# Order of the LSTM work items where skip 3 hands over to skip 4, and the steps at which the output part sums are added

A Trainium2 kernel in raw Bass, reviewed for correctness before it was run.

## The reference

~~~python
import numpy as np
import jax
import jax.numpy as jnp
def _softmax(x, axis=-1):
    return jax.nn.softmax(x, axis=axis)
def _gelu(x):
    return jax.nn.gelu(x, approximate=True)
def _silu(x):
    return jax.nn.silu(x)
def _sigmoid(x):
    return jax.nn.sigmoid(x)
def _layernorm(x, axis=-1, eps=1e-05):
    m = jnp.mean(x, axis=axis, keepdims=True)
    v = jnp.var(x, axis=axis, keepdims=True)
    return (x - m) / jnp.sqrt(v + eps)
def _scatter_add(tgt, idx, src, axis=0):
    return tgt.at[idx].add(src)
def _segment_sum(src, seg, n):
    return jax.ops.segment_sum(src, seg, n)
kernel_name = 'mk_adj_preln_d2_adj_r2_fe60d5'
def setup_inputs(seed: int=0):
    np.random.seed(seed)
    _w = jnp.asarray
    def _rec_inputs():
        import jax
        import jax.numpy as jnp
        _gk = jax.random.key(seed)
        x = -0.0005207 + 1.001 * jax.random.normal(jax.random.fold_in(_gk, 1), (64, 128, 128), jnp.float32)
        _w = (1.0 + jnp.arange(128, dtype=jnp.float32)) ** (-0.5)
        _w = _w / _w.mean()
        _pij = jnp.clip(0.03125 * _w[:, None] * _w[None, :], 0.0, 1.0)
        _a = jax.random.uniform(jax.random.fold_in(_gk, 2), (128, 128)) < _pij
        _a = jnp.logical_or(_a, jnp.eye(128, dtype=bool))
        _af = _a.astype(jnp.float32)
        adj = _af
        return (x, adj)
    x, adj = _rec_inputs()
    def _L0_gnn_setup():
        import jax, jax.numpy as jnp
        import numpy as np
        B, N, IN_DIM, OUT_DIM, H = (2, 2048, 128, 128, 4)
        HEAD_DIM = OUT_DIM // H
        EDGE_P = 0.01
        key = jax.random.key(seed)
        k1, k2, k3 = jax.random.split(key, 3)
        h = jax.random.normal(k1, (B, N, IN_DIM), dtype=jnp.float32)
        W = jax.random.normal(k2, (IN_DIM, 3 * OUT_DIM), dtype=jnp.float32) / np.sqrt(IN_DIM)
        adj = (jax.random.uniform(k3, (N, N)) < EDGE_P).astype(jnp.float32)
        adj = jnp.maximum(adj, jnp.eye(N, dtype=jnp.float32))
        return {'h': h, 'W': W, 'adj': adj}
    _L0_gnn_all = _L0_gnn_setup()
    _L0_gnn_in = {k: v for k, v in _L0_gnn_all.items() if k in ('W',)}
    del _L0_gnn_all
    def _L1_gnn_setup():
        import jax, jax.numpy as jnp
        import numpy as np
        B, T, D, H = (64, 1024, 128, 128)
        MAX_SKIP = 4
        def _lstm_last(Wih, Whh, bih, bhh, xs):
            N, _, Hd = xs.shape
            bias = bih + bhh
            def step(carry, x_t):
                h, c = carry
                g = x_t @ Wih.T + h @ Whh.T + bias
                i, f, gg, o = jnp.split(g, 4, axis=-1)
                c = jax.nn.sigmoid(f) * c + jax.nn.sigmoid(i) * jnp.tanh(gg)
                h = jax.nn.sigmoid(o) * jnp.tanh(c)
                return ((h, c), None)
            init = (jnp.zeros((N, Hd), xs.dtype), jnp.zeros((N, Hd), xs.dtype))
            (h_last, _), _ = jax.lax.scan(step, init, jnp.swapaxes(xs, 0, 1))
            return h_last
        key = jax.random.key(seed)
        ks = jax.random.split(key, 8)
        s = 0.05
        x = jax.random.normal(ks[0], (B, T, D), jnp.float32)
        adj = jax.random.uniform(ks[1], (T, T), jnp.float32) / T
        Wg0 = jax.random.normal(ks[2], (D, H), jnp.float32) * s
        bg0 = jnp.zeros((H,), jnp.float32)
        Wg1 = jax.random.normal(ks[3], (H, H), jnp.float32) * s
        bg1 = jnp.zeros((H,), jnp.float32)
        Wih = jax.random.normal(ks[4], (MAX_SKIP, 4 * H, H), jnp.float32) * s
        Whh = jax.random.normal(ks[5], (MAX_SKIP, 4 * H, H), jnp.float32) * s
        bih = jax.random.normal(ks[6], (MAX_SKIP, 4 * H), jnp.float32) * s
        bhh = jax.random.normal(ks[7], (MAX_SKIP, 4 * H), jnp.float32) * s
        return dict(x=x, adj=adj, Wg0=Wg0, bg0=bg0, Wg1=Wg1, bg1=bg1, Wih=Wih, Whh=Whh, bih=bih, bhh=bhh)
    _L1_gnn_all = _L1_gnn_setup()
    _L1_gnn_in = {k: v for k, v in _L1_gnn_all.items() if k in ('Wg0', 'bg0', 'Wg1', 'bg1', 'Wih', 'Whh', 'bih', 'bhh')}
    del _L1_gnn_all
    return {'x': x, 'adj': adj, 'L0_gnn_W': _L0_gnn_in['W'], 'L1_gnn_Wg0': _L1_gnn_in['Wg0'], 'L1_gnn_bg0': _L1_gnn_in['bg0'], 'L1_gnn_Wg1': _L1_gnn_in['Wg1'], 'L1_gnn_bg1': _L1_gnn_in['bg1'], 'L1_gnn_Wih': _L1_gnn_in['Wih'], 'L1_gnn_Whh': _L1_gnn_in['Whh'], 'L1_gnn_bih': _L1_gnn_in['bih'], 'L1_gnn_bhh': _L1_gnn_in['bhh']}
def reference(x, adj, L0_gnn_W, L1_gnn_Wg0, L1_gnn_bg0, L1_gnn_Wg1, L1_gnn_bg1, L1_gnn_Wih, L1_gnn_Whh, L1_gnn_bih, L1_gnn_bhh):
    import jax
    import jax.numpy as jnp
    def _L0_gnn_ref(h, W, adj):
        import jax, jax.numpy as jnp
        import numpy as np
        B, N, IN_DIM, OUT_DIM, H = (2, 2048, 128, 128, 4)
        HEAD_DIM = OUT_DIM // H
        EDGE_P = 0.01
        Bn, Nn, _ = h.shape
        qkv = h @ W
        qkv = qkv.reshape(Bn, Nn, 3, H, HEAD_DIM).transpose(2, 0, 3, 1, 4)
        q, k, v = (qkv[0], qkv[1], qkv[2])
        mask = jnp.where(adj == 0, -jnp.inf, 0.0)
        scores = jnp.einsum('bhid,bhjd->bhij', q, k) / np.sqrt(HEAD_DIM) + mask
        attn = jax.nn.softmax(scores, axis=-1)
        out = jnp.einsum('bhij,bhjd->bhid', attn, v)
        return out.transpose(0, 2, 1, 3).reshape(Bn, Nn, OUT_DIM)
    def _L1_gnn_ref(x, adj, Wg0, bg0, Wg1, bg1, Wih, Whh, bih, bhh):
        import jax, jax.numpy as jnp
        import numpy as np
        B, T, D, H = (64, 1024, 128, 128)
        MAX_SKIP = 4
        def _lstm_last(Wih, Whh, bih, bhh, xs):
            N, _, Hd = xs.shape
            bias = bih + bhh
            def step(carry, x_t):
                h, c = carry
                g = x_t @ Wih.T + h @ Whh.T + bias
                i, f, gg, o = jnp.split(g, 4, axis=-1)
                c = jax.nn.sigmoid(f) * c + jax.nn.sigmoid(i) * jnp.tanh(gg)
                h = jax.nn.sigmoid(o) * jnp.tanh(c)
                return ((h, c), None)
            init = (jnp.zeros((N, Hd), xs.dtype), jnp.zeros((N, Hd), xs.dtype))
            (h_last, _), _ = jax.lax.scan(step, init, jnp.swapaxes(xs, 0, 1))
            return h_last
        h = jax.nn.relu(jnp.einsum('ts,bsh->bth', adj, x @ Wg0 + bg0))
        h = jax.nn.relu(jnp.einsum('ts,bsh->bth', adj, h @ Wg1 + bg1))
        Bv, Tv, Hd = h.shape
        for p in range(1, MAX_SKIP + 1):
            nw = Tv // p
            wins = h[:, :nw * p, :].reshape(Bv * nw, p, Hd)
            last = _lstm_last(Wih[p - 1], Whh[p - 1], bih[p - 1], bhh[p - 1], wins)
            idx = jnp.arange(nw) * p + (p - 1)
            h = h.at[:, idx, :].set(last.reshape(Bv, nw, Hd))
        return h
    h = jnp.maximum(_layernorm(x, axis=-1), 0.0)
    x = x + _L0_gnn_ref(h, L0_gnn_W, adj)
    h = jnp.maximum(_layernorm(x, axis=-1), 0.0)
    x = x + _L1_gnn_ref(h, adj, L1_gnn_Wg0, L1_gnn_bg0, L1_gnn_Wg1, L1_gnn_bg1, L1_gnn_Wih, L1_gnn_Whh, L1_gnn_bih, L1_gnn_bhh)
    return x
_drawn_inputs = setup_inputs
def setup_inputs(seed=0):
    import zlib
    import numpy as np
    out = dict(_drawn_inputs(seed))
    spreads = {'L1_gnn_bg0': (0.0, 0.1), 'L1_gnn_bg1': (0.0, 0.446)}
    factors = {'L1_gnn_Whh': 8.0, 'L1_gnn_bih': 3.384, 'L1_gnn_bhh': 3.408}
    for name, (base, spread) in spreads.items():
        noise = np.random.default_rng([zlib.crc32(name.encode()), seed]).standard_normal(out[name].shape)
        drawn = base * np.exp(spread * noise) if base else spread * noise
        out[name] = jnp.asarray(drawn.astype(out[name].dtype))
    for name, factor in factors.items():
        out[name] = (out[name] * factor).astype(out[name].dtype)
    return out
~~~

## The kernel before

This version passed the check below.

Parts that the change does not touch are left out, as marked.

~~~python
from contextlib import ExitStack
import concourse.bass as bass
from concourse import mybir
F32 = mybir.dt.float32
F32R = mybir.dt.float32r
BF16 = mybir.dt.bfloat16
ALU = mybir.AluOpType
ACT = mybir.ActivationFunctionType
AX_X = mybir.AxisListType.X
ds = bass.ds
LN_EPS = 1e-5
MASKED = -1e30
BANK = 512
MAX_SKIP = 4
def gnn_block(
    nc: bass.Bass,
    x: bass.AP,
    adj: bass.AP,
    W_qkv: bass.AP,
    Wg0: bass.AP,
    bg0: bass.AP,
    Wg1: bass.AP,
    bg1: bass.AP,
    Wih: bass.AP,
    Whh: bass.AP,
    bih: bass.AP,
    bhh: bass.AP,
    out: bass.AP,
):
    B, N, D = x.shape
    P = 128
    assert N == P and D == P
    HEADS = 4
    HD = D // HEADS
    SCALE = float(HD) ** -0.5
    GB = BANK // N
    GROUPS = B // GB
    GT = GB * N
    GATES = 4
    OUT = "out"
    BATCHES = {1: 4, 2: 8, 3: 8, 4: 16}
    CHUNKS = {p: B // cb for p, cb in BATCHES.items()}
    LOOPED = {2: 2, 3: 2, 4: 0}
    SLOTS = {1: 3, 2: 4, 3: 6, 4: 4}
    def slots_of(p, t, chunk):
        if p == 1:
            return 2, 2
        if p in (2, 3):
            return 2 * t + (t + chunk) % 2, 2 * (t - 1) + (t - 1 + chunk) % 2
        return chunk % SLOTS[p], chunk % SLOTS[p]
    def width(p):
        return BATCHES[p] * (N // p)
    class Item:
        def __init__(self, p, t, chunk, n, par, buf, slots, later, steps, splits, needs, ahead, waits):
            self.splits = splits
            self.follows, self.reuse = 0, 0
            self.needs, self.ahead = needs, ahead
            self.waits = waits
            self.p, self.t, self.chunk, self.n = p, t, chunk, n
            self.par = par
            self.buf = buf
            self.slots = slots
            self.later, self.steps = later, steps
        def moved(self, rounds, items):
            later = sum(1 for i in items if i.t != 0)
            return Item(self.p, self.t, self.chunk + rounds * 2, self.n + rounds * len(items),
                        self.par, self.buf, self.slots, self.later + rounds * later, self.steps + rounds * len(items),
                        self.splits + rounds * len(items),
                        self.needs + rounds * self.ahead, self.ahead, self.waits)
    segments = []
    number = later_steps = steps_before = splits_before = 0
    done_at, all_made = {}, []
    def is_final(it):
        return it.p == MAX_SKIP and it.t == it.p - 1
    def made(p, t, chunk):
        nonlocal number, later_steps, steps_before, splits_before
        if t == OUT:
            needs = 0
        elif t:
            needs = done_at[p, t - 1, chunk]
        elif p > 1:
            ratio = BATCHES[p] // BATCHES[p - 1]
            if p == 2:
                needs = done_at.get((1, 0, CHUNKS[1] - 1), 0) if chunk % 2 == (CHUNKS[2] - 1) % 2 else 0
            else:
                needs = done_at[p - 1, p - 2, ratio * chunk + ratio - 1]
        else:
            needs = 0
        it = Item(p, t, chunk, number, number % 2 if number >= AHEAD else 0, steps_before % 2,
                  t != OUT and slots_of(p, t, chunk), later_steps, steps_before, splits_before, needs, 0, needs > 0)
        it.follows = int(bool(all_made) and all_made[-1].t == OUT)
        if len(all_made) > 1 and all_made[-2].t == OUT:
            it.reuse = (all_made[-2].chunk + 1) * (BATCHES[p] // BATCHES[1])
        all_made.append(it)
        if t != OUT and not is_final(it):
            done_at[p, t, chunk] = splits_before + 1
            splits_before += 1
        number += 1
        later_steps += t not in (0, OUT)
        steps_before += t != OUT
        return it
    def straight(p, t, chunk):
        segments.append((1, [made(p, t, chunk)]))
    AHEAD = 3
    for p in range(2, MAX_SKIP + 1):
        d, last_diagonal = 0, CHUNKS[p] + p - 2
        while d <= last_diagonal:
            if LOOPED[p] and d == CHUNKS[p] - 2 * LOOPED[p]:
                here = [(t, d + e - t) for e in range(2) for t in range(p)]
                assert len(here) % 2 == 0
                rounds = [[made(p, t, c + 2 * r) for t, c in here] for r in range(LOOPED[p])]
                for m, it in enumerate(rounds[0]):
                    it.ahead = rounds[1][m].needs - it.needs
                    assert all(it.needs + r * it.ahead >= rounds[r][m].needs for r in range(LOOPED[p]))
                    assert all(it.needs + r * it.ahead < rounds[r][m].splits for r in range(LOOPED[p]))
                segments.append((LOOPED[p], rounds[0]))
                d += 2 * LOOPED[p]
                continue
            for t in range(p):
                if d == last_diagonal and p < MAX_SKIP:
                    break
                if 0 <= d - t < CHUNKS[p]:
                    straight(p, t, d - t)
                    if p == MAX_SKIP and CHUNKS[p] <= d < last_diagonal and d - t == CHUNKS[p] - 1:
                        straight(p, OUT, d - CHUNKS[p])
                    if d == 0 and p > 2:
                        straight(p - 1, p - 2, CHUNKS[p - 1] - 1)
                    if number == AHEAD + 1:
                        straight(1, 0, CHUNKS[1] - 1)
            d += 1
    for chunk in range(CHUNKS[MAX_SKIP] - 2, CHUNKS[MAX_SKIP]):
        straight(MAX_SKIP, OUT, chunk)
    early = [items[0] for rounds, items in segments[:AHEAD]]
    assert all(rounds == 1 for rounds, items in segments[:AHEAD])
    def banks_free(it, j):
        return it.steps * 4 + (j + 1 if it in early else j - 3 + 4 * it.follows)
    def gates_read(it, j):
        return it.steps * 4 + (4 + j)
    def walk(eng, visit):
        prev = early[-1]
        for rounds, items in segments[AHEAD:]:
            if rounds == 1:
                for it in items:
                    visit(it, prev)
                    prev = it
                continue
            assert prev.p == items[-1].p and prev.t == items[-1].t and prev.n + 1 == items[0].n
            with eng.Fori(0, rounds) as r:
                back = items[-1].moved(-1, items).moved(r, items)
                for it in items:
                    it = it.moved(r, items)
                    visit(it, back)
                    back = it
            prev = items[-1].moved(rounds - 1, items)
        visit(None, prev)
    with ExitStack() as ctx:
        def sb(name, shape, dt=F32):
            return ctx.enter_context(nc.sbuf_tensor(name, shape, dt))
        def sem(name):
            return ctx.enter_context(nc.semaphore(name))
        X = sb("X", [P, B, D])
        H_hi = sb("H_hi", [P, B * N], F32R)
        H_lo = sb("H_lo", [P, B * N], F32R)
        W_hi = sb("W_hi", [P, 2, MAX_SKIP, GATES * P], F32R)
        W_lo = sb("W_lo", [P, 2, MAX_SKIP, GATES * P], F32R)
        ident = sb("ident", [P, P])
        ident_bf = sb("ident_bf", [P, P], BF16)
        mask = sb("mask", [P, N], BF16)
        adj_sb = sb("adj_sb", [P, N])
        adjT = sb("adjT", [P, N])
        wv = sb("wv", [P, D])
        wqk_hi = sb("wqk_hi", [P, 2 * D], F32R)
        wqk_lo = sb("wqk_lo", [P, 2 * D], F32R)
        wg = sb("wg", [P, 2, D])
        PART = 32
        ROWS = 3 * PART
        bg_rows = sb("bg_rows", [ROWS, 2, D])
        bg_parts = sb("bg_parts", [ROWS, 2, D], F32R)
        sums_parts = sb("sums_parts", [ROWS, N], F32R)
        ones_f = sb("ones_f", [P, ROWS])
        bias_rows = sb("bias_rows", [2 * MAX_SKIP * GATES, P])
        bias_2 = sb("bias_2", [P, 2 * MAX_SKIP * GATES])
        bias = sb("bias", [P, MAX_SKIP * GATES])
        half_bias = sb("half_bias", [P, GATES])
        stats = sb("stats", [P, 2, GB, 6])
        mv = sb("mv", [P, 2, GB, 2])
        veps = sb("veps", [P, 2, GB])
        rstd = sb("rstd", [P, 2, GB])
        minus_half = sb("minus_half", [P, GB])
        pause = sb("pause", [P, 1])
        released = sb("released", [P, 2])
        rmax = sb("rmax", [P, HEADS * GB])
        rec = sb("rec", [P, GB * HEADS])
        STATE = max(SLOTS[p] * width(p) for p in range(1, MAX_SKIP + 1))
        S_hi = sb("S_hi", [P, STATE], F32R)
        S_lo = sb("S_lo", [P, STATE], F32R)
        V = 2 * GB * HEADS * (HD + 1)
        ARENA = 26 * GT
        arena = sb("arena", [P, ARENA])
        at = [0]
        def take(n):
            v = arena[:, at[0]:at[0] + n]
            at[0] += n
            return v
        tokens_first = lambda: take(GT).rearrange("p (b d) -> p b d", b=GB)
        xn = tokens_first()
        hT = take(GT)
        hT_hi = S_hi[:, 0:2 * GT].rearrange("p (s n) -> p s n", s=2)
        hT_lo = S_lo[:, 0:2 * GT].rearrange("p (s n) -> p s n", s=2)
        qT, kT, att = take(GT), take(GT), take(GT)
        v_sb = take(V).rearrange("p (s b h d) -> p s b h d", s=2, b=GB, h=HEADS)
        prob = take(HEADS * GT)
        wqk_raw = prob[:, 0:2 * D]
        probT = take(HEADS * GT).rearrange("p (h n) -> p h n", h=HEADS)
        at[0] = attention_end = 16 * GT
        xn2 = tokens_first()
        hn2 = xn2.rearrange("p b d -> p (b d)")
        h1, u2T = take(GT), take(GT)
        act_i, act_g, act_o, u1T = take(GT), take(GT), take(GT), take(GT)
        assert at[0] <= ARENA
        C = MAX_SKIP * GATES
        wst = [X[:, B - 2 * C:B - C, :], X[:, B - C:B, :]]
        EARLY = (B - 2 * C) // GB
        at[0] = 0
        pair = lambda: take(2 * BANK).rearrange("p (s n) -> p s n", s=2)
        sig_i, tanh_g, sig_f, sig_o, ig, tanh_c, h_f = (pair() for _ in range(7))
        assert at[0] + 2 * width(2) == attention_end
        cell = take(STATE)
        OUT_GROUPS = BATCHES[MAX_SKIP] // GB
        HALF = OUT_GROUPS // 2
        h_sums = take(2 * OUT_GROUPS * GT).rearrange("p (s g n) -> p s g n", s=2, g=OUT_GROUPS)
        assert at[0] <= ARENA
        def last_tokens(T):
            p = MAX_SKIP
            v = T.rearrange("k g (n b) -> k g n b", b=GB)
            return v.rearrange("k g (w q) b -> k g w q b", q=p)[:, :, :, p - 1, :]
        ps = ctx.enter_context(nc.psum_tensor("ps", [P, 8, BANK], F32))
        psS = ps[:, 0:HEADS, :]
        psA = ps[:, 6, :]
        psB = ps[:, 7, :]
        psQ = ps[:, 4, :]
        psK = ps[:, 5, :]
        psX = {True: psK, False: psB}
        psO = ps[:, 4:6, :]
        def psW(m):
            return ps[:, m, :] if m < MAX_SKIP else (psA, psQ, psB, psA)[m - MAX_SKIP]
        x_loaded = sem("x_loaded")
        w_loaded = sem("w_loaded")
        wg_loaded = sem("wg_loaded")
        wih_loaded = sem("wih_loaded")
        whh_loaded = sem("whh_loaded")
        bg_loaded = sem("bg_loaded")
        ones_set = sem("ones_set")
        bg_zeroed = sem("bg_zeroed")
        sums_done = sem("sums_done")
        sums_hi = sem("sums_hi")
        sums_ready = sem("sums_ready")
        parts_hi = sem("parts_hi")
        bg_ready = sem("bg_ready")
        consts = sem("consts")
        pool_chain = sem("pool_chain")
        wT_done = sem("wT_done")
        w_hi_done = sem("w_hi_done")
        w_lo_done = sem("w_lo_done")
        adjT_done = sem("adjT_done")
        prep_done = sem("prep_done")
        bias_ready = sem("bias_ready")
# ... lines 268 to 346 left out
        class Step:
            def __init__(self, k, at=None):
# ... lines 349 to 353 left out
                self.prep = at < 2
                self.weights = range(at * MAX_SKIP, (at + 1) * MAX_SKIP)
        def pipeline(eng, iteration):
            iteration(Step(0))
# ... lines 358 to 366 left out
        def _(sp):
# ... lines 368 to 380 left out
            with sp.Fori(2, EARLY) as g:
                sp.wait_ge(x_loaded, g * 16)
                load(g)
            sp.wait_ge(wT_done, 2 * MAX_SKIP)
            with sp.Fori(EARLY, GROUPS) as g:
                sp.wait_ge(x_loaded, g * 16)
# ... lines 387 to 398 left out
        def _(pool):
# ... lines 400 to 429 left out
            def visit(it, prev):
                if it and it.t != 0 and it.t != OUT:
                    w = width(it.p)
                    pool.wait_ge(gate_acts, gates_read(it, 2))
# ... lines 434 to 440 left out
        def _(act):
# ... lines 442 to 468 left out
            def gates(it, prev):
                w = width(it.p)
                for j, (gate, func, to) in enumerate(((0, ACT.Sigmoid, sig_i), (2, ACT.Tanh, tanh_g),
                                                      (1, ACT.Sigmoid, sig_f), (3, ACT.Sigmoid, sig_o))):
                    if it.t == 0 and gate == 1:
                        continue
                    if j == 0:
# ... lines 476 to 480 left out
                    a_.activation(to[:, it.buf, 0:w], ps[:, 4 * it.par + j, 0:w], func, bias=bias[:, col:col + 1])\
                        .then_inc(gate_acts, 2 if it.t == 0 and j == 1 else 1)
                    if j == 0 and prev and prev.t != OUT:
                        tanh(prev)
            def visit(it, prev):
                if it and it.t != OUT:
                    gates(it, prev)
                    return
# ... lines 489 to 494 left out
            def read_weight(m):
                read(W_hi[:, m // MAX_SKIP, m % MAX_SKIP, :], psW(m), wT_done, m + 1, w_hi_done)
            act.wait_ge(w_loaded, 16 * 5)
            a_.activation(wqk_hi[:], wqk_raw, ACT.Copy).then_inc(wqk_hi_ready, 1)
# ... lines 499 to 523 left out
            def fill(s):
# ... lines 525 to 527 left out
                read(kT[:], psK, k_done, k + 1, k_ready)
                if not s.mid:
                    read_weight(2)
                    read_weight(3)
# ... lines 532 to 595 left out
        def _(pe):
# ... lines 597 to 626 left out
            def graph_linear_2(g, first):
                def bias():
                    pe.wait_ge(u2T_ready, g + 1)
                    if not first:
                        pe.wait_ge(first_acts, g * 3)
                    mm(by_token(psB), bg_parts[:, 1, :], sums_parts[:].unsqueeze(2).to_broadcast([ROWS, N, GB]),
# ... lines 633 to 639 left out
            def first_gate(s, m, gate):
                if not s.finish:
                    return
                g = s.k - 3
# ... lines 644 to 651 left out
            def interleave(short, long, first=0):
                for m, one in enumerate(short):
                    one()
                    if m >= first and m - first < len(long):
                        long[m - first]()
                for one in long[max(0, len(short) - first):]:
# ... lines 658 to 686 left out
            def visit(it, prev):
# ... lines 688 to 708 left out
                for j, gate in enumerate((0, 2, 1, 3)):
                    if it.t == 0 and gate == 1:
                        continue
                    if prev is early[-1] and j == 3:
                        pe.wait_ge(H_ready, GROUPS)
                    pe.wait_ge(gate_acts, banks_free(it, j))
# ... lines 715 to 723 left out
                    for m, (o, wt, v) in enumerate(terms):
                        l = mm(o, wt, v, start=m == 0, stop=m == len(terms) - 1)
                    l.then_inc(gate_sums, 2 if it.t == 0 and j == 1 else 1)
            pe.wait_ge(xn_ready, 1)
            transposed(psB, xn).then_inc(xnT_done, 1)
# ... lines 729 to 731 left out
            def transpose_weight(m):
                w = wst[m // MAX_SKIP][:, GATES * (m % MAX_SKIP):GATES * (m % MAX_SKIP + 1), :]
                transposed(psW(m), w).then_inc(wT_done, 1)
            pe.wait_ge(wih_loaded, 16)
# ... lines 736 to 757 left out
            def fill(s):
                k = s.k
                value(s)
                pe.wait_ge(hT_lo_ready, k + 1)
                if not s.mid:
                    pe.wait_ge(wqk_ready, 1)
                interleave([], project(s, psQ, 0, q_done))
                interleave([], project(s, psK, D, k_done))
                if not s.mid:
                    transpose_weight(2)
                    pe.wait_ge(sums_ready, 1)
# ... lines 769 to 771 left out
                if s.mid:
# ... lines 773 to 782 left out
                    pe.wait_ge(q_ready, k + 1)
                    pe.wait_ge(w_lo_done, 2 * MAX_SKIP - 2)
                    interleave([], attend(s, 0))
                    transpose_prob(s, 1)
# ... lines 787 to 793 left out
                else:
                    pe.wait_ge(w_lo_done, MAX_SKIP)
                    put_mask((2, 3))
                pe.wait_ge(k_ready, k + 1)
                scores()
            def iteration(s):
# ... lines 800 to 806 left out
                if s.front:
                    pe.wait_ge(hT_lo_ready, k + 1)
                    if s.at == 2:
                        pe.wait_ge(w_lo_done, 2 * MAX_SKIP)
                    pe.wait_ge(att_read, 2 * k - 3)
                    interleave([], project(s, psQ, 0, q_done))
                if s.finish:
                    interleave([], graph_linear_2(k - 3, not s.after))
                if s.front:
                    value(s)
# ... lines 817 to 858 left out
            pipeline(pe, iteration)
            walk(pe, visit)
        @block.vector
        def _(dve):
            v_ = nc.vector
            def moments(layer, g, stats_ready, var, ve):
                for b in range(GB):
                    l = v_.bn_stats(stats[:, layer, b, :], X[:, ds(g * GB + b, 1), :].rearrange("p a d -> p (a d)"))
                l.then_inc(stats_ready, 1)
                dve.wait_ge(stats_ready, g + 1)
                v_.memset(pause[:], 0.0)
                for b in range(GB):
                    l = v_.bn_aggr(mv[:, layer, b, :], stats[:, layer, b, :])
                l.then_inc(var, 1)
                dve.wait_ge(var, g + 1)
                v_.tensor_scalar(veps[:, layer, :], mv[:, layer, :, 1], LN_EPS, None, ALU.add).then_inc(ve, 1)
            def normalize(layer, g, to, rstd_ready, ready):
                dve.wait_ge(rstd_ready, g + 1)
                for b in range(GB):
                    l = v_.tensor_scalar(to[:, b, :], X[:, ds(g * GB + b, 1), :].rearrange("p a d -> p (a d)"),
                                         mv[:, layer, b, 0:1], rstd[:, layer, b:b + 1], ALU.subtract, ALU.mult)
                l.then_inc(ready, 1)
            def split_hT(count, par):
                dve.wait_ge(hT_hi_ready, count)
                v_.tensor_tensor(hT_lo[:, par, :], hT, hT_hi[:, par, :].bitcast(F32), ALU.subtract)\
                    .then_inc(hT_lo_ready, 1)
            def split_weight(m):
                dve.wait_ge(w_hi_done, m + 1)
                v_.tensor_tensor(W_lo[:, m // MAX_SKIP, m % MAX_SKIP, :], psW(m),
                                 W_hi[:, m // MAX_SKIP, m % MAX_SKIP, :].bitcast(F32), ALU.subtract)\
                    .then_inc(w_lo_done, 1)
            v_.memset(ones_f[:], 1.0).then_inc(ones_set, 1)
            dve.wait_ge(x_loaded, 16)
            moments(0, 0, stats1, var1, veps1)
            normalize(0, 0, xn, rstd1, xn_ready)
            dve.wait_ge(adjT_done, 1)
            v_.tensor_scalar(mask[:], adj_sb[:], 0.0, MASKED, ALU.is_equal, ALU.mult)
            v_.tensor_copy(adjT[:], ps[:, 2, 0:P])
            v_.tensor_copy(bias_2[:], ps[:, 2, P:P + 2 * C]).then_inc(prep_done, 1)
            dve.wait_ge(wqk_hi_ready, 1)
            v_.tensor_tensor(wqk_lo[:], wqk_raw, wqk_hi[:].bitcast(F32), ALU.subtract).then_inc(wqk_ready, 1)
            dve.wait_ge(x_loaded, 32)
            moments(0, 1, stats1, var1, veps1)
            split_hT(1, 0)
            dve.wait_ge(sums_done, 1)
            v_.tensor_copy(sums_parts[:], ps[0:ROWS, 3, 0:N]).then_inc(sums_hi, 1)
            dve.wait_ge(sums_hi, 1)
            mid, end = slice(PART, 2 * PART), slice(2 * PART, ROWS)
            v_.tensor_tensor(sums_parts[mid, :], ps[mid, 3, 0:N], sums_parts[mid, :].bitcast(F32), ALU.subtract)\
                .then_inc(sums_ready, 1)
            split_weight(0)
            split_weight(1)
            dve.wait_ge(xnT_done, 1)
            normalize(0, 1, xn, rstd1, xn_ready)
            split_weight(2)
            split_weight(3)
            v_.tensor_tensor(bias[:], bias_2[:, 0:C], bias_2[:, C:2 * C], ALU.add).then_inc(bias_ready, 1)
            dve.wait_ge(bias_ready, 1)
            v_.tensor_scalar(half_bias[:], bias[:, 0:GATES], 0.5, None, ALU.mult)
            dve.wait_ge(bg_loaded, 16 * 6)
            v_.tensor_copy(bg_parts[:], bg_rows[:]).then_inc(parts_hi, 1)
            dve.wait_ge(parts_hi, 1)
            v_.tensor_tensor(bg_parts[end, :, :], bg_rows[end, :, :], bg_parts[end, :, :].bitcast(F32), ALU.subtract)\
                .then_inc(bg_ready, 1)
            s3 = psS.rearrange("p h (b n) -> p (h b) n", n=N)
            o4 = psO[:, :, 0:2 * GB * (HD + 1)].rearrange("p a (b h d) -> p a b h d", h=2, d=HD + 1)
            rec4 = rec[:].rearrange("p (a b h) -> p a b h", a=2, h=2)
            att5 = att.rearrange("p (b a h d) -> p a b h d", a=2, h=2, d=HD)
            def shift(s, half):
                dve.wait_ge(scores_done, s.k * 2 - 1 + half)
                part = slice(2 * half * GB, 2 * (half + 1) * GB)
                v_.tensor_reduce(rmax[:, part], s3[:, part, :], AX_X, ALU.max).then_inc(max_ready, 1)
                dve.wait_ge(max_ready, s.k * 2 - 1 + half)
                v_.tensor_tensor(prob.rearrange("p (c n) -> p c n", n=N)[:, part, :], s3[:, part, :],
                                 rmax[:, part].unsqueeze(2).to_broadcast([P, 2 * GB, N]), ALU.subtract)\
                    .then_inc(shifted, 1)
            def over_sums(s, half):
                dve.wait_ge(att_done, s.k * 2 - 1 + half)
                v_.reciprocal(rec4[:, half], o4[:, half, :, :, HD]).then_inc(rec_ready, 1)
                dve.wait_ge(rec_ready, s.k * 2 - 1 + half)
                v_.tensor_tensor(att5[:, half], o4[:, half, :, :, 0:HD],
                                 rec4[:, half].unsqueeze(3).to_broadcast([P, GB, 2, HD]), ALU.mult).then_inc(att_read, 1)
                dve.wait_ge(att_read, s.k * 2 - 1 + half)
                heads = slice(half * 2 * HD, (half + 1) * 2 * HD)
                xg = X[:, ds(s.k * GB - GB, GB), heads]
                v_.tensor_tensor(xg, xg, att.rearrange("p (b d) -> p b d", b=GB)[:, :, heads], ALU.add)\
                    .then_inc(x2_ready, 1)
            def first_cell_part(g):
                dve.wait_ge(first_acts, g * 3 + 2)
                v_.scalar_tensor_tensor(act_g[:], act_i[:], 1.0, act_g[:], ALU.add, ALU.mult).then_inc(first_cell, 1)
            def first_h_part(g):
                dve.wait_ge(first_acts, g * 3 + 3)
                v_.scalar_tensor_tensor(act_o[:], act_o[:], 1.0, act_i[:], ALU.add, ALU.mult).then_inc(first_h, 1)
            def first_split(g):
                at_ = ds(g * GT, GT)
                dve.wait_ge(first_h, g + 1)
                v_.tensor_scalar(H_hi[:, at_], act_o[:], 0.5, None, ALU.mult).then_inc(first_hi, 1)
                dve.wait_ge(first_hi, g + 1)
                v_.scalar_tensor_tensor(H_lo[:, at_], act_o[:], 0.5, H_hi[:, at_].bitcast(F32),
                                        ALU.mult, ALU.subtract).then_inc(first_done, 1)
            def output_lo(g):
                dve.wait_ge(H_hi_ready, g + 1)
                at_ = ds(g * GT, GT)
                v_.scalar_tensor_tensor(H_lo[:, at_], psB, 0.0, H_hi[:, at_].bitcast(F32),
                                        ALU.max, ALU.subtract).then_inc(H_ready, 1)
            def cell_part(it):
                w = width(it.p)
                c = slot(cell, it)
                dve.wait_ge(gate_acts, gates_read(it, 2 if it.t == 0 else 3))
                if it.t == 0:
                    v_.tensor_tensor(c, sig_i[:, it.buf, 0:w], tanh_g[:, it.buf, 0:w], ALU.mult).then_inc(cells, 1)
                    return
                v_.tensor_tensor(c, sig_f[:, it.buf, 0:w], slot(cell, it, before=1), ALU.mult).then_inc(fc_ready, 1)
                dve.wait_ge(fc_ready, it.later + 1)
                dve.wait_ge(ig_ready, it.later + 1)
                v_.tensor_tensor(c, c, ig[:, it.buf, 0:w], ALU.add).then_inc(cells, 1)
            def state(it):
                w = width(it.p)
                dve.wait_ge(gate_acts, gates_read(it, 4))
                dve.wait_ge(tanhs, it.steps + 1)
                v_.tensor_tensor(h_f[:, it.buf, 0:w], sig_o[:, it.buf, 0:w], tanh_c[:, it.buf, 0:w], ALU.mult)\
                    .then_inc(h_f_ready, 1)
            def split(it):
                h = h_f[:, it.buf, 0:width(it.p)]
                if it.t == it.p - 1:
                    hi, lo = tokens(H_hi, it), tokens(H_lo, it)
                    h = as_tokens(h, it)
                else:
                    hi, lo = slot(S_hi, it), slot(S_lo, it)
                dve.wait_ge(h_f_ready, it.steps + (2 + 1))
                v_.tensor_scalar(hi, h, 1.0, None, ALU.mult).then_inc(s_hi_ready, 1)
                dve.wait_ge(s_hi_ready, it.splits + 1)
                v_.tensor_tensor(lo, h, hi.bitcast(F32), ALU.subtract).then_inc(steps, 1)
            def add_parts(chunk, groups):
                p = MAX_SKIP
                dve.wait_ge(steps, done_at[p - 1, p - 2, 2 * chunk + 1])
                for j in groups:
                    at_ = slice((chunk * OUT_GROUPS + j) * GT, (chunk * OUT_GROUPS + j + 1) * GT)
                    v_.tensor_tensor(h_sums[:, chunk % 2, j, :], H_hi[:, at_].bitcast(F32), H_lo[:, at_].bitcast(F32),
                                     ALU.add).then_inc(parts_added, 1)
            PARTS = {(0, 0): (0, (0, 1)), (1, 0): (0, (2, 3)), (0, 1): (1, (0, 1)), (1, 1): (1, (2, 3)),
                     (2, 2): (2, (0, 1)), (3, 1): (2, (2, 3)), (3, 2): (3, (0, 1, 2, 3))}
            def final_state(it):
                w = width(it.p)
                dve.wait_ge(gate_acts, gates_read(it, 4))
                dve.wait_ge(tanhs, it.steps + 1)
                dve.wait_ge(parts_added, (it.chunk + 1) * OUT_GROUPS)
                o, c = as_tokens(sig_o[:, it.buf, 0:w], it), as_tokens(tanh_c[:, it.buf, 0:w], it)
                to = last_tokens(h_sums[:, it.chunk % 2])
                for m in range(2):
                    part = slice(m * HALF, (m + 1) * HALF)
                    v_.tensor_tensor(to[:, part], o[:, part], c[:, part], ALU.mult).then_inc(h_sum, 1)
                dve.wait_ge(h_sum, 2 * it.chunk + 2)
                v_.memset(released[:, 0:1], 0.0).then_inc(h_f_ready, 1)
            def add_output(it, js):
                for j in js:
                    g = it.chunk * OUT_GROUPS + j
                    dve.wait_ge(gate_sums, it.n * 4 + (j + 1))
                    xg = X[:, g * GB:(g + 1) * GB, :]
                    v_.tensor_tensor(xg, xg, batches(ps[:, 4 * it.par + j, :]), ALU.add).then_inc(out_ready, 1)
            def visit(it, prev):
                out = it and it.t == OUT
                first = HALF if out and it.chunk == CHUNKS[MAX_SKIP] - 2 else 0
                if first:
                    add_output(it, range(first))
                if prev and prev.t != OUT:
                    if is_final(prev):
                        final_state(prev)
                    else:
                        state(prev)
                        if not (it and it.t == 0):
                            split(prev)
                if it and not out:
                    cell_part(it)
                if prev and prev.t != OUT and it and it.t == 0 and not is_final(prev):
                    split(prev)
                if it and it.p == MAX_SKIP and (it.t, it.chunk) in PARTS:
                    add_parts(*PARTS[it.t, it.chunk])
                if out:
                    add_output(it, range(first, OUT_GROUPS))
            def last_iteration(k):
                v_.memset(released[:, 0:1], 0.0).then_inc(cells, 2)
                v_.memset(released[:, 1:2], 0.0).then_inc(h_f_ready, 2)
                dve.wait_ge(x2_ready, 2 * k - 2)
                moments(1, k - 2, stats2, var2, veps2)
                normalize(1, k - 2, xn2, rstd2, xn2_ready)
                output_lo(k - 3)
                visit(early[0], None)
                first_h_part(k - 4)
                first_split(k - 4)
                visit(early[1], early[0])
                first_cell_part(k - 3)
                first_h_part(k - 3)
                first_split(k - 3)
                visit(early[2], early[1])
                output_lo(k - 2)
            def iteration(s):
                k = s.k
                if s.last:
                    last_iteration(k)
                    return
                if s.mid:
                    shift(s, 0)
                if s.back:
                    dve.wait_ge(x2_ready, 2 * k - 2)
                    moments(1, k - 2, stats2, var2, veps2)
                if s.after:
                    first_h_part(k - 4)
                if s.finish:
                    output_lo(k - 3)
                if s.mid:
                    shift(s, 1)
                if s.prep and s.mid:
                    for m in s.weights:
                        split_weight(m)
                if s.back:
                    normalize(1, k - 2, xn2, rstd2, xn2_ready)
                if s.next2:
                    dve.wait_ge(x_loaded, k * 16 + 48)
                    dve.wait_ge(xn_ready, k + 2)
                    moments(0, k + 2, stats1, var1, veps1)
                if s.mid:
                    over_sums(s, 0)
                if s.after:
                    first_split(k - 4)
                if s.next1:
                    split_hT(k + 2, 1 - s.par)
                if s.finish:
                    first_cell_part(k - 3)
                if s.mid:
                    over_sums(s, 1)
            pipeline(dve, iteration)
            walk(dve, visit)
_INS = ['x', 'adj', 'L0_gnn_W', 'L1_gnn_Wg0', 'L1_gnn_bg0', 'L1_gnn_Wg1', 'L1_gnn_bg1', 'L1_gnn_Wih', 'L1_gnn_Whh',
        'L1_gnn_bih', 'L1_gnn_bhh']
def kernel(**inputs):
    import numpy as _np
    import concourse.bacc as _bacc
    from concourse import mybir as _mybir
    from concourse.bass_utils import run_bass_kernel_spmd as _run
    nc = _bacc.Bacc("TRN2", target_bir_lowering=False, num_devices=1)
    arrays, args = {}, []
    for name in _INS:
        a = _np.ascontiguousarray(inputs[name])
        arrays[f"in_{name}_dram"] = a
        args.append(nc.dram_tensor(f"in_{name}_dram", a.shape, _mybir.dt.from_np(a.dtype), kind="ExternalInput").ap())
    shape = inputs['x'].shape
    args.append(nc.dram_tensor("out_0_dram", shape, _mybir.dt.float32, kind="ExternalOutput").ap())
    gnn_block(nc, *args)
    r = _run(nc, [arrays], core_ids=[0])
    return r.results[0]["out_0_dram"]
~~~

## The change

The schedule runs the windowed LSTM steps as a list of items (p, t, chunk) that all engines walk in the same order. The change moves the first step of skip 4's second chunk one place earlier, ahead of the last step of skip 3. That puts another item between the dependent steps at the handover, so their latency is hidden better. The part sums `H_hi + H_lo` for output chunks 0 and 1 move to later skip-4 items, away from the vector engine's busy handover.

~~~diff
--- before.py
+++ after.py
@@ -118,13 +118,15 @@
                 continue
             for t in range(p):
                 if d == last_diagonal and p < MAX_SKIP:
                     break
-                if 0 <= d - t < CHUNKS[p]:
+                if 0 <= d - t < CHUNKS[p] and not (p == MAX_SKIP and (t, d) == (0, 1)):
                     straight(p, t, d - t)
                     if p == MAX_SKIP and CHUNKS[p] <= d < last_diagonal and d - t == CHUNKS[p] - 1:
                         straight(p, OUT, d - CHUNKS[p])
                     if d == 0 and p > 2:
+                        if p == MAX_SKIP:
+                            straight(p, 0, 1)
                         straight(p - 1, p - 2, CHUNKS[p - 1] - 1)
                     if number == AHEAD + 1:
                         straight(1, 0, CHUNKS[1] - 1)
             d += 1
@@ -995,9 +997,9 @@
                 for j in groups:
                     at_ = slice((chunk * OUT_GROUPS + j) * GT, (chunk * OUT_GROUPS + j + 1) * GT)
                     v_.tensor_tensor(h_sums[:, chunk % 2, j, :], H_hi[:, at_].bitcast(F32), H_lo[:, at_].bitcast(F32),
                                      ALU.add).then_inc(parts_added, 1)
-            PARTS = {(0, 0): (0, (0, 1)), (1, 0): (0, (2, 3)), (0, 1): (1, (0, 1)), (1, 1): (1, (2, 3)),
+            PARTS = {(1, 1): (0, (0, 1)), (2, 0): (0, (2, 3)), (1, 2): (1, (0, 1)), (2, 1): (1, (2, 3)),
                      (2, 2): (2, (0, 1)), (3, 1): (2, (2, 3)), (3, 2): (3, (0, 1, 2, 3))}
             def final_state(it):
                 w = width(it.p)
                 dve.wait_ge(gate_acts, gates_read(it, 4))
~~~

## The check

The check is the build for the chip, then a run in the instruction-level simulator with its race detector on. The run must end, and the outputs must be finite and agree with the reference within bounds. The ways it can end:

A. it passes
B. a data race: two accesses to the same memory (SBUF, PSUM or DRAM) that nothing orders, a PSUM bank conflict among them
C. a semaphore race: a wait that different increments can meet, or an increment or clear that is not ordered with a wait and can change what the wait sees
D. deadlock or hang: instructions wait on each other for ever, whether the build finds the cycle, the simulator stops, or the run times out
E. NaN or inf turns up in an output or on the way
F. wrong values: finite, but they differ from the reference by more than the check allows
G. a read of memory that was never written or still holds another tile's data, or an access out of bounds
H. the build refuses the kernel: no space, an operand or instruction that the hardware rules do not allow, or a check of the builder such as low-precision accumulation
I. the chip stops the program with an error

## The review, before the run

**Order of items.** For p = 4, d = 0 the list used to read (4,0,0), (3,2,7), (4,0,1), (4,1,0). It now reads (4,0,0), (4,0,1), (3,2,7), (4,1,0). The guard `(t, d) == (0, 1)` drops the old place of (4,0,1), so every item is still made exactly once.

**Build-time lookups, safe.** (4,0,1) needs `done_at[3, 2, 3]`, which the p = 3 loop has already set. (4,1,0) needs `done_at[4, 0, 0]` and (4,0,3) needs `done_at[3, 2, 7]`; both exist when asked for.

**Counts, safe.** `par`, `buf`, `steps` and `splits` are numbered in list order, and every engine walks that same list. A t = 0 item still adds 1 + 2 + 1 = 4 to `gate_acts` and to `gate_sums`. No new wait cycle appears.

**PARTS, safe.** Chunk 0 is added at (4,1,1) and (4,2,0), before `final_state` of (4,3,0). Chunk 1 is added at (4,1,2) and (4,2,1), before (4,3,1). All 16 `parts_added` increments remain, in chunk order. Final skip-4 steps do not write `H_hi` or `H_lo`, so a later read sees the same data. The entries that reuse an `h_sums` half are unchanged.

**State slots, least trust.** `S_hi`, `S_lo` and `cell` are shared by skips 2, 3 and 4. The body of `slot` is not shown, but `STATE = max(SLOTS[p] * width(p) ...)` = 2048 points to a stride of `width(p)`.
- Skip 3 has width 8 · 42 = 336. (3,2,7) reads its predecessor from slot 2·1 + (1+7)%2 = 2, columns 672–1007.
- Skip 4 has width 16 · 32 = 512. (4,0,1) owns slot 1, columns 512–1023, which covers that whole range.

In the old order the reader (3,2,7) came before the writer (4,0,1). The PE's program order and (4,0,1)'s own `gate_sums` therefore protected the slot. Now the writer comes first, and `slots_of` was not changed.

**S_hi and S_lo.** In `visit((3,2,7), prev=(4,0,1))` the vector engine runs `state(prev)` and then `split(prev)`, which writes columns 512–1023.
- What precedes that write is `gate_acts >= gates_read((4,0,1), 4)`, `tanhs`, and its own `h_f_ready` and `s_hi_ready`.
- ACT issues `tanh(prev)` right after gate j = 0 of (3,2,7), so the write is ordered after the PE's first gate only.
- The PE's matmuls for gates 2, 1 and 3 of (3,2,7) still read the skip-3 state at columns 672–1007.
- Their `banks_free` wait, 4·steps + j − 3, only asks for activations of (4,0,0). Their `needs` is `done_at[3, 1, 7]`, met earlier.

Nothing orders these PE reads against the vector engine's write, in either direction. That is a write-after-read race in SBUF, independent of timing.

**Cell, the second damage.** `cell_part((4,0,1))` writes `cell` columns 512–1023. The next `cell_part((3,2,7))` then computes `sig_f * slot(cell, it, before=1)` from columns 672–1007. Both run on the vector engine, and between them `state(prev)` waits for `tanhs`, which ACT's `tanh(prev)` raises after its own wait for `cells`, so this is no race. It multiplies the forget gate by another item's cell state, so the last tokens of the skip-3 windows in batches 56–63 come out finite and wrong. (4,0,3) then consumes them.

**Other slots, safe.** (4,0,0) covers columns 0–511, where only skip-3 slots 0 and 1 lie, and both are finished with. (3,2,7) writes `cell` slot 5, columns 1680–2015, inside skip-4 slot 3, which (4,0,3) uses only later. `sig_*`, `tanh_c` and `h_f` alternate by `steps % 2`, as before.

**Numerics and memory.** No dtype, shape or PSUM flag changes, and every buffer read has been written. The race detector should speak before the outputs are compared. If it missed the race, the cell overwrite would fail the value check.

A 4%, B 74%, C 2%, D 2%, E 1%, F 15%, G 1%, H 1%, I 0%

Forecast: B

## The result

The version failed with a data race.

~~~text
RaceCondition: Single-core race (core 0)
WRITE(S_hi) without proper synchronization with prior op READ(S_hi) which is PE instruction #2261, but this WRITE is only synchronized with PE instructions through #2243.
Prior Instruction I-3520 :  PE Matmult out=[dt.float32@ps_set+1536:[[4096, 128], [1, 336]]] in=[dt.float32r@S_hi_set+672:[[2048, 128], [1, 336]], dt.float32r@W_lo_set+3456:[[4096, 128], [1, 128]]] start_tensor_calc=False stop_tensor_calc=True tile_size=(128, 128) tile_position=(0, 0)  update:S[gate_sums]++1
Current Instruction I-5303 : DVE TensorScalarPtr wait:S[h_f_ready]>=44 out=[dt.float32r@S_hi_set+512:[[2048, 128], [1, 512]]] in=[dt.float32@arena_set+6656:[[13312, 128], [1, 512]], 1] op0=AluOpType.mult reverse0=False op1=AluOpType.bypass reverse1=False apply_transpose=False is_tensor_scalar_addr=False is_scalar_tensor_tensor=False is_tensor_tensor_scan=False negate_second_output=False  update:S[s_hi_ready]++1
~~~

## The repair

A later version passed the same check. Against the failing version:

~~~diff
--- before.py
+++ after.py
@@ -113,25 +113,23 @@
                     it.ahead = rounds[1][m].needs - it.needs
                     assert all(it.needs + r * it.ahead >= rounds[r][m].needs for r in range(LOOPED[p]))
                     assert all(it.needs + r * it.ahead < rounds[r][m].splits for r in range(LOOPED[p]))
                 segments.append((LOOPED[p], rounds[0]))
                 d += 2 * LOOPED[p]
                 continue
             for t in range(p):
                 if d == last_diagonal and p < MAX_SKIP:
                     break
-                if 0 <= d - t < CHUNKS[p] and not (p == MAX_SKIP and (t, d) == (0, 1)):
+                if 0 <= d - t < CHUNKS[p]:
                     straight(p, t, d - t)
                     if p == MAX_SKIP and CHUNKS[p] <= d < last_diagonal and d - t == CHUNKS[p] - 1:
                         straight(p, OUT, d - CHUNKS[p])
                     if d == 0 and p > 2:
-                        if p == MAX_SKIP:
-                            straight(p, 0, 1)
                         straight(p - 1, p - 2, CHUNKS[p - 1] - 1)
                     if number == AHEAD + 1:
                         straight(1, 0, CHUNKS[1] - 1)
             d += 1
     for chunk in range(CHUNKS[MAX_SKIP] - 2, CHUNKS[MAX_SKIP]):
         straight(MAX_SKIP, OUT, chunk)
     early = [items[0] for rounds, items in segments[:AHEAD]]
     assert all(rounds == 1 for rounds, items in segments[:AHEAD])
     def banks_free(it, j):
~~~

## Which parts matter

Each of these was run through the same check:

- only the part of the repair at lines 122 to 122 (from `if 0 <= d - t < CHUNKS[p] and not (p == MAX_SKIP and (t, d) == (0, 1))`) of the failing version: failed with a data race, as before

## Why

**The fault.** The change makes (4,0,1) before (3,2,7), by the new `straight(p, 0, 1)` and the guard `not (p == MAX_SKIP and (t, d) == (0, 1))`. `slots_of` still gives both items the columns it gave in the old order.
- For (3,2,7) the previous state is in slot 2·1 + (1+7)%2 = 2. Skip 3 is 8·42 = 336 wide, so that is columns 672–1007.
- (4,0,1) owns slot 1 of width 512, columns 512–1023, which covers all of it.

**The write in the message.** The DVE write is `S_hi_set+512`, 512 columns, waiting for `h_f_ready]>=44`. `split` waits for `it.steps + (2 + 1)`, so steps is 41. The list gives:
- 16 items in the skip-2 part: 15 of skip 2 plus (1,0,15);
- 24 items in the skip-3 part: 23 of skip 3 plus (2,1,7);
- then (4,0,0) at 40, (4,0,1) at 41 and (3,2,7) at 42.

The writer is (4,0,1).

**The read in the message.** The PE read is `S_hi_set+672`, 336 columns, into `ps_set+1536`.
- 1536/512 is bank 3. Item 42 has `par` 0, so j = 3 of (3,2,7), gate 3.
- `W_lo_set+3456` = 2048 + 2·512 + 3·128: second weight set, skip 3, gate 3.

**Order of events.** In `visit((3,2,7), prev=(4,0,1))` the vector engine runs `state(prev)` and `split(prev)`.
- The newest PE work it has heard of comes through `tanhs`. ACT issues `tanh(prev)` right after gate j = 0 of (3,2,7).
- The matmuls of j = 1, 2, 3 follow with no order against the write. The tool counts PE #2243 as known and #2261 as the reader, 18 later. That fits three gates of six matmuls, though the list of terms is left out.
- From the other side, `banks_free` for j = 3 is 4·42 + 0, which asks only for the activations of (4,0,0).

In the old order (3,2,7) came first. `split` of (4,0,1) needs the activations of (4,0,1). Those need its `gate_sums`, which the PE raises after all matmuls of (3,2,7) in program order.

**The repair.** It takes out `straight(p, 0, 1)` and the guard, so (4,0,1) returns to its place after (3,2,7). That restores the ordering path above and is a cure, not a way to quiet the detector.
- Putting back the `if` alone was run and still failed with a data race. The early `straight(p, 0, 1)` remains, and the item is now made a second time at d = 1.
- Deleting only `straight(p, 0, 1)` was not run. By the code, (4,0,1) would never be made, and (4,1,1) would find no `done_at[4, 0, 1]`.
- The two lines therefore go together.

The moved `PARTS` entries stay in the version that passed, so under the restored order they cause no failure, and the message names `S_hi`, which `add_parts` does not touch.

**Not settled.** If `slot` lays `cell` out as it does `S_hi`, the same reorder makes `cell_part((4,0,1))` overwrite `cell` columns 512–1023 before `cell_part((3,2,7))` reads columns 672–1007. The body of `slot` is left out, and the run stopped at the race, so wrong values from this were not observed. Keeping the new order with disjoint columns for the handover items is also not run.

## On a chip

Yes. The Trainium skill, "Trainium Architecture — The Big Picture", says engines are ordered only through semaphores and that unsynchronised access to the same memory is a real hazard; whether the PE reads old or new state on a given run depends on timing, which nothing shows. By the code, the `cell` overwrite would give wrong values whatever the timing, if `slot` lays that buffer out as the message shows for `S_hi`.

## The review in hindsight

The review was right, in letter and in cause. The deciding step was turning slot numbers into columns for both skips: 672–1007 for the state that (3,2,7) reads, 512–1023 for (4,0,1). Those are the offsets and lengths in the message.

The second step was to ask what the write really waits for. "ACT issues `tanh(prev)` right after gate j = 0 of (3,2,7), so the write is ordered after the PE's first gate only" fits what the tool states: synchronised through #2243, with the reader at #2261. The review also checked the other direction through `banks_free`, so the PE's waits could not close the gap.

The layout behind `slot` was inferred from `STATE`, and the message confirms it for `S_hi`. The `cell` damage rests on the same inference; the runs neither confirm nor deny it. Its finding that the moved `PARTS` entries are safe is borne out by the passing version, which keeps them, though under the restored order.

## What to carry to other kernels

When a change reorders work items that share a buffer, write out the element range of each item in numbers, above all where items of different widths cut the same buffer into slots. For every pair whose order is swapped, ask whether the old order was the only thing that put the reader before the writer. Then follow the writer's semaphore back to the exact instruction of the reading engine that it covers; a signal raised after the first of several groups says nothing about the later ones.
